# A change to a kernel

A Trainium2 kernel in raw Bass. Each change is traced through the code before it is run; then its result is given, and at the end why.

## The inputs

From the reference program:

~~~python
kernel_name = 'mk_xattn_ffn_d4_seqx_r8_6072d8'
~~~

The reference program's inputs, by name, type and shape:

~~~text
x: float32 [4, 512, 128]
ctx_1024: float32 [4, 32, 128]
mask_B_ik0: int32 [4]
mask_Bx1xSxS2_bk1: bool [4, 1, 512, 32]
L0_xattn_Wq: float32 [128, 512]
L0_xattn_Wk: float32 [128, 512]
L0_xattn_Wv: float32 [128, 512]
L0_xattn_Wo: float32 [512, 128]
L0_xattn_bo: float32 [128]
L0_ffn_gate_w: float32 [8, 128]
L0_ffn_gate_b: float32 [8]
L0_ffn_expert_bias: float32 [8]
L0_ffn_w1: float32 [8, 128, 512]
L0_ffn_b1: float32 [8, 512]
L0_ffn_w2: float32 [8, 512, 128]
L0_ffn_b2: float32 [8, 128]
L1_xattn_Wq: float32 [128, 128]
L1_xattn_Wk: float32 [128, 128]
L1_xattn_Wv: float32 [128, 128]
L1_xattn_Wo: float32 [128, 128]
L1_ffn_gate: float32 [128, 16]
L1_ffn_W1: float32 [16, 128, 256]
L1_ffn_b1: float32 [16, 256]
L1_ffn_W2: float32 [16, 256, 128]
L1_ffn_b2: float32 [16, 128]
L2_xattn_Wq: float32 [128, 128]
L2_xattn_bq: float32 [128]
L2_xattn_Wk: float32 [128, 128]
L2_xattn_bk: float32 [128]
L2_xattn_Wv: float32 [128, 128]
L2_xattn_bv: float32 [128]
L2_xattn_Wo: float32 [128, 128]
L2_xattn_bo: float32 [128]
L2_ffn_fast_b: float32 [16, 16]
L2_ffn_w_fc: float32 [512, 128]
L2_ffn_w_proj: float32 [128, 512]
L2_ffn_u: float32 [512, 16]
L2_ffn_v: float32 [16, 128]
L2_ffn_gate: float32 []
L3_xattn_Wq: float32 [128, 128]
L3_xattn_Wk: float32 [128, 128]
L3_xattn_Wv: float32 [128, 128]
L3_xattn_Wo: float32 [128, 128]
L3_ffn_signatures_raw: float32 [64, 128]
L3_ffn_knot_values: float32 [8]
L3_ffn_temperature: float32 [1]
L3_ffn_compress_w1: float32 [128, 32]
L3_ffn_compress_b1: float32 [32]
L3_ffn_compress_w2: float32 [32, 2]
L3_ffn_compress_b2: float32 [2]
L3_ffn_spline_w1: float32 [64, 2, 16]
L3_ffn_spline_b1: float32 [64, 16]
L3_ffn_spline_w2: float32 [64, 16, 1]
L3_ffn_spline_b2: float32 [64, 1]
L3_ffn_directions: float32 [64, 128]
L3_ffn_norm_gamma: float32 [128]
L3_ffn_norm_beta: float32 [128]
L3_ffn_output_scale: float32 [1]
~~~

## The kernel

This version passes the check below. Parts that the changes do not touch are left out, as marked.

~~~python
from contextlib import ExitStack
import concourse.bass as bass
from concourse import mybir
F32 = mybir.dt.float32
F32R = mybir.dt.float32r
U8 = mybir.dt.uint8
I32 = mybir.dt.int32
ALU = mybir.AluOpType
ACT = mybir.ActivationFunctionType
AX_X = mybir.AxisListType.X
P = 128
B, S, D = 4, 512, 128
W = S // P
# ... lines 14 to 18 left out
EPS = 1e-5
# ... lines 20 to 23 left out
KNOTS = 8
CL, TPC = 8, 8
NT = CL * TPC
T = B * W
# ... lines 28 to 31 left out
GRID = 16
TAB = 4 * GRID + 1 + D
COMP = 32
def build(nc, A, out):
    ctx = ExitStack()
    with ctx:
        def sb(name, cols, parts=P, dt=F32):
            return ctx.enter_context(nc.sbuf_tensor(name, [parts, cols], dt))
        def sem(name):
            return ctx.enter_context(nc.semaphore(name))
        x = sb("x", B * S)
        bank = [ctx.enter_context(nc.psum_tensor(f"bank{i}", [P, 512], F32)) for i in range(8)]
        xT_ps, s_ps, e_ps, o_ps, y_ps = bank[0], bank[2:4], bank[4:6], [bank[6], bank[1]], bank[7]
        ident = sb("ident", P)
        ones = sb("ones", P)
        onerow = sb("onerow", P, parts=1)
# ... lines 48 to 54 stand in the diff
        rstd = sb("rstd", W)
        nmr = sb("nmr", W)
        xn = sb("xn", S)
        ctxT = sb("ctxT", B * SK)
        peT = sb("peT", SK)
        hcT = sb("hcT", B * SK)
        ctxR = sb("ctxR", B * P)
# ... lines 62 to 81 left out
        aB = {2: VW0, 4: VW0, 6: sb("aB6", B * 512)}
# ... lines 83 to 94 left out
        xnT_all = sb("xnT_all", B * S)
# ... lines 96 to 110 left out
        before = sb("before", 16 * 16)
# ... lines 112 to 121 left out
        slots = sb("slots", 3 * T, dt=I32)
        esc = A0[0:1, 0:64 * 16]
        es_f = sb("es_f", 64, parts=1)
        es = sb("es", 64, parts=1, dt=I32)
# ... lines 126 to 145 left out
        raw = sb("raw", NT)
        sgq = sb("sgq", 2 * NT)
        rhs7 = sb("rhs7", CL + NT)
        csum = sb("csum", 2 * CL)
        cw1 = sb("cw1", COMP)
        cb1 = sb("cb1", 1, parts=COMP)
        cw2 = sb("cw2", 2, parts=COMP)
        cb2 = sb("cb2", 2)
        table = sb("table", TAB, parts=NT)
        knots = sb("knots", KNOTS)
        dknots = sb("dknots", KNOTS)
# ... lines 157 to 164 stand in the diff
        h7 = e_sb[0:COMP, 0:2 * S]
        comp7 = sb("comp7", T * 2)
        par7 = kB[:, 0:T * (TAB - D)]
        g7, g7b = (kB[:, T * (TAB - D) + i * T * GRID:T * (TAB - D) + (i + 1) * T * GRID] for i in range(2))
        mag7 = sb("mag7", T)
        y7 = h_sb[:, 0:B * S]
        xb7 = h_sb[:, B * S:2 * B * S]
        xn7 = vZ[:, 0:B * S]
# ... lines 173 to 183 left out
        s_var = sem("s_var")
        s_rstd = sem("s_rstd")
        s_xn = sem("s_xn")
        s_xT = sem("s_xT")
        s_xnT = sem("s_xnT")
# ... lines 189 to 195 left out
        s_pw = sem("s_pw")
# ... lines 197 to 205 left out
        s_on = sem("s_on")
# ... lines 207 to 209 left out
        s_res = sem("s_res")
# ... lines 211 to 231 left out
        s_yb = sem("s_yb")
        s_ys = [sem(f"s_ys{r}") for r in range(2)]
        s_gat = [sem(f"s_gat{b}") for b in range(B)]
        s_gad = sem("s_gad")
        s_h5, s_r5, s_q5 = sem("s_h5"), sem("s_r5"), sem("s_q5")
        s_sc, s_hc7, s_hg7, s_cp7, s_cb7, s_th7 = (sem(n) for n in (
            "s_sc", "s_hc7", "s_hg7", "s_cp7", "s_cb7", "s_th7"))
# ... lines 239 to 244 stand in the diff
        def one_bank(b):
# ... lines 246 to 251 stand in the diff
        att_before = {2: 0, 4: 4, 6: 8}
        moe_before = {1: 0, 3: 4}
        tile_before = {1: 0, 3: SLOT_TILES[1]}
        gather_before = {1: 0, 3: 16 * T * TOPK[1]}
        landed = {1: 16 * W * TOPK[1], 3: 16 * W * (TOPK[1] + TOPK[3])}
        def norm_no(l, b):
            return {(5, 0): 19, (4, 3): 20}.get((l, b), 4 * l + b)
        NSL = max(SLOT_TILES.values())
        xbuf = nc.dram_tensor("xbuf", (NSL * P, D), F32, kind="Internal").ap()
        ybuf = nc.dram_tensor("ybuf", (NSL * P, D), F32, kind="Internal").ap()
        def groups(buf):
            return buf.rearrange("(g w p) f -> p g w f", w=GT, p=P)
# ... lines 264 to 266 left out
        def _(sp):
# ... lines 268 to 316 left out
            load(s_c7, cw1[:, :], A["L3_ffn_compress_w1"])
            load(s_c7, cb1[:, :], A["cb1"])
            load(s_c7, cw2[:, :], A["L3_ffn_compress_w2"])
            load(s_c7, cb2[:, :], rows(A["L3_ffn_compress_b2"]))
            load(s_c7, table[:, :], A["table"])
            load(s_c7, knots[:, :], rows(A["L3_ffn_knot_values"]))
            load(s_c7, temp[:, 0:1], rows(A["L3_ffn_temperature"]))
# ... lines 324 to 359 left out
            for b in range(B):
                sp.wait_ge(s_o7, b + 1)
                sp.dma_start(out[b].rearrange("(w p) f -> p w f", p=P),
                             tile_of(y7, b, S).rearrange("p (w f) -> p w f", w=W)).then_inc(s_out, 16)
            sp.wait_ge(s_out, 16 * B)
        @block.gpsimd
        def _(pool):
            nc.gpsimd.memset(mhalf[:, :], -0.5).then_inc(s_set, 1)
            nc.gpsimd.memset(onerow[:, :], 1.0).then_inc(s_set, 1)
            nc.gpsimd.memset(ones[:, :], 1.0).then_inc(s_res, 1)
# ... lines 370 to 372 left out
            nc.gpsimd.memset(zero[:, :], 0.0).then_inc(s_set, 1)
            nc.gpsimd.memset(gsel[:, :], 0.0).then_inc(s_set, 1)
            pool.wait_ge(s_set, 7)
            pool.wait_ge(s_res, 1)
            def power(n):
                pool.wait_ge(s_var, n + 1)
# ... lines 379 to 385 stand in the diff
                pool.wait_ge(s_slot, 1 if l == 1 else 2)
                pool.wait_ge(s_zero, loads["s_zero"])
                for k in range(TOPK[l]):
                    for t in range(T):
                        c = k * T + t
                        nc.gpsimd.indirect_dma_start(xbuf[0:SLOT_TILES[l] * P], bass.IndirectOffsetOnAxis(slots[:, c:c + 1], 0), tile_of(xn_all, t), None).then_inc(s_sc_x, 16)
# ... lines 392 to 397 left out
            def add_bo(b):
                pool.wait_ge(s_xn, norm_no(4, b) + 1)
                nc.gpsimd.tensor_tensor(tile_of(x, b, S).rearrange("p (w f) -> p w f", w=W),
                                        tile_of(x, b, S).rearrange("p (w f) -> p w f", w=W),
                                        bo4[:, :].unsqueeze(1).to_broadcast([P, W, D]), ALU.add).then_inc(s_bo, 1)
            for n in range(2 * B):
                power(n)
            for l in MOE:
# ... lines 406 to 419 left out
                else:
                    power(norm_no(5, 0))
                    power(norm_no(4, 3))
                    add_bo(B - 1)
                    for n in range(21, 24):
                        power(n)
            for n in range(24, 32):
                power(n)
            pool.wait_ge(s_c7, loads["s_c7"])
            for b in range(B):
                pool.wait_ge(s_res, 21)
# ... lines 431 to 439 stand in the diff
            def bn(n, src):
                for w in range(W):
                    v.bn_stats(stats[:, w * 6:w * 6 + 6], src(w))
                dve.drain()
                if n:
                    dve.wait_ge(s_rstd, n)
                for w in range(W):
                    v.bn_aggr(mv[:, 2 * w:2 * w + 2], stats[:, w * 6:w * 6 + 6])
                dve.drain()
                v.tensor_scalar_add(veps[:, :], mv[:, 1:2 * W:2], EPS).then_inc(s_var, 1)
            def stats_of(n, b):
                dve.drain()
                bn(n, lambda w: tile_of(x, b * W + w))
            def normed(n, b, dst=None):
                dve.wait_ge(s_rstd, n + 1)
                if n:
                    dve.wait_ge(s_xT, n)
                for w in range(W):
                    i = v.tensor_scalar(tile_of(xn if dst is None else dst, w), tile_of(x, b * W + w), mv[:, 2 * w:2 * w + 1],
                                        rstd[:, w:w + 1], ALU.subtract, ALU.mult)
# ... lines 460 to 463 left out
            def add_y(layer, b):
# ... lines 465 to 469 left out
                v.tensor_tensor(tile_of(x, b, S), tile_of(x, b, S), y[:, :], ALU.add).then_inc(s_res, 1)
# ... lines 471 to 473 left out
            v.tensor_tensor(hcT[:, :].rearrange("p (b j) -> p b j", b=B), ctxT[:, :].rearrange("p (b j) -> p b j", b=B),
                            peT[:, :].unsqueeze(1).to_broadcast([P, B, SK]), ALU.add)
            v.tensor_copy(ctxR[:, :].rearrange("p (b r j) -> p b r j", b=B, r=HC),
                          ctxT[:, :].rearrange("p (b j) -> p b j", b=B).unsqueeze(2).to_broadcast([P, B, HC, SK])).then_inc(s_hc, 1)
# ... lines 478 to 496 left out
            def prepare(l):
# ... lines 498 to 503 left out
                if l == 4:
                    v.tensor_reduce(wqs[:, 0:1], wq[l][:, :], AX_X, ALU.add)
                    dve.drain()
                    v.tensor_tensor(wqs[:, 1:2], bq[:, :], wqs[:, 0:1], ALU.subtract)
                    dve.drain()
                    v.tensor_scalar(wqs[:, 0:1], wqs[:, 1:2], 1.0 / D, None, ALU.mult)
                    dve.drain()
                    v.tensor_scalar(wq[l][:, :], wq[l][:, :], wqs[:, 0:1], None, ALU.add)
                for b in range(B):
                    v.tensor_tensor(kB[:, b * 512:(b + 1) * 512].rearrange("p (h j) -> p h j", h=H),
                                    kT[:, b * SK:(b + 1) * SK].unsqueeze(1).to_broadcast([P, H, SK]),
                                    mask16[:, :].unsqueeze(2).to_broadcast([P, H, SK]), ALU.mult).then_inc(s_kB, 1)
                dve.wait_ge(s_v, i_l + 1)
                vb = vB[l][:, :].rearrange("p (t c) -> p t c", c=VC)
                v.tensor_tensor(vb[:, :, 0:HC * DH].rearrange("p t (h d) -> p t h d", h=HC),
                                bank[1][:, :].rearrange("p (t h d) -> p t h d", h=HC, d=DH),
                                mask4[:, :].unsqueeze(1).unsqueeze(3).to_broadcast([P, B * 4, HC, DH]), ALU.mult)
                v.tensor_copy(vb[:, :, HC * DH:VC], mask4[:, :].unsqueeze(1).to_broadcast([P, B * 4, HC])).then_inc(s_vB, 1)
            def ternary(wt, s0, parts):
# ... lines 523 to 525 left out
                v.tensor_reduce(sc5[:, s0:s0 + parts], ab[:, :].rearrange("p (c f) -> p c f", c=parts), AX_X, ALU.add)
# ... lines 527 to 532 left out
                for c in range(parts):
                    k = s0 + c
                    v.tensor_scalar(ab[:, c * n:(c + 1) * n], wt[:, c * n:(c + 1) * n], sc5[:, 4 + k:5 + k], sc5[:, k:k + 1], ALU.is_gt, ALU.mult)
                    v.tensor_scalar(t5[:, c * n:(c + 1) * n], wt[:, c * n:(c + 1) * n], sc5[:, 8 + k:9 + k], sc5[:, k:k + 1], ALU.is_lt, ALU.mult)
                dve.drain()
                v.tensor_tensor(ab[:, :], ab[:, :], t5[:, :], ALU.subtract).then_inc(s_pv, 1)
# ... lines 539 to 554 left out
            def prepare7():
                dve.wait_ge(s_c7, loads["s_c7"])
                v.tensor_scalar(sgq[:, 0:NT], raw[:, :], 0.3, None, ALU.is_gt)
                v.tensor_scalar(sgq[:, NT:2 * NT], raw[:, :], -0.3, None, ALU.is_lt)
                dve.drain()
                v.tensor_tensor(sgq[:, 0:NT], sgq[:, 0:NT], sgq[:, NT:2 * NT], ALU.subtract)
                dve.drain()
                v.tensor_tensor(sgq[:, 0:NT], sgq[:, 0:NT], raw[:, :], ALU.subtract)
                dve.drain()
                sigs = rhs7[:, CL:CL + NT]
                v.tensor_tensor(sigs, raw[:, :], sgq[:, 0:NT], ALU.add)
# ... lines 566 to 581 left out
                v.tensor_scalar(temp[:, 1:2], temp[:, 0:1], -1.0, None, ALU.mult).then_inc(s_pv, 1)
            wide = [P, 32, KW]
            def w_scores(b):
# ... lines 585 to 588 left out
                v.tensor_tensor(tile_of(p0, b % 2, 256).rearrange("p (g j) -> p g j", j=KW), s,
                                m0[:, :].unsqueeze(2).to_broadcast(wide), ALU.subtract).then_inc(s_sub0, 1)
            def w_probs(b):
# ... lines 592 to 597 left out
                v.tensor_tensor(e, e, r0[:, :].unsqueeze(2).to_broadcast(wide), ALU.mult).then_inc(s_p0, 1)
# ... lines 599 to 619 left out
            def max_sub(l, t):
# ... lines 621 to 634 left out
                v.tensor_tensor(tile_of(e_sb, t % 2, 512).rearrange("p (h j) -> p h j", h=H), s,
                                m.unsqueeze(2).to_broadcast([P, H, SK]), ALU.subtract).then_inc(s_sub, 1)
            def normalise(l, p):
# ... lines 638 to 645 left out
                v.tensor_tensor(tile_of(on, p % 2, 2 * P).rearrange("p (c h d) -> p c h d", c=8, h=HC),
                                o[:, :, 0:HC * DH].rearrange("p c (h d) -> p c h d", h=HC),
                                r.unsqueeze(3).to_broadcast([P, 8, HC, DH]), ALU.mult).then_inc(s_on, 1)
            def period(l, t):
                if 0 <= t + 1 < T:
                    max_sub(l, t + 1)
                if t >= 3 and t % 2 and t < T + 3:
                    normalise(l, (t - 3) // 2)
                if l == 2 and t in (3, 7):
                    b = (t + 5) // W
                    add_experts(1, b)
                    stats_of(norm_no(2, b), b)
                if l == 4 and t in (2, 6, 10):
                    b = (t + 2) // W
                    add_experts(3, b)
                    stats_of(norm_no(4, b), b)
                if l == 6 and t == 1:
                    stats_of(norm_no(6, 3), 3)
                if t >= 8 and t % W == 0 and t < 8 + T:
                    b = t // W - 2
                    add_y(l, b)
                    stats_of(norm_no(l + 1, b), b)
            def first_largest(one, vals, n):
                w_ = [P, T, n]
                most, first = gred[:, 0:T], gred[:, T:2 * T]
                v.tensor_reduce(most, vals, AX_X, ALU.max)
                dve.drain()
                v.tensor_tensor(one, vals, most.unsqueeze(2).to_broadcast(w_), ALU.is_equal)
                dve.drain()
                v.tensor_tensor(one, one, desc[:, 16 - n:16].unsqueeze(1).to_broadcast(w_), ALU.mult)
                dve.drain()
                v.tensor_reduce(first, one, AX_X, ALU.max)
                dve.drain()
                v.tensor_tensor(one, one, first.unsqueeze(2).to_broadcast(w_), ALU.is_equal)
                dve.drain()
            def gating(l):
# ... lines 682 to 703 left out
                v.tensor_tensor(three(gv), logit, most.unsqueeze(2).to_broadcast(w_), ALU.subtract).then_inc(s_gsub, 1)
# ... lines 705 to 736 left out
                for k_ in range(3):
                    v.tensor_reduce(gk[:, k_ * T:(k_ + 1) * T], three(slot_of[k_]), AX_X, ALU.add)
                dve.drain()
            def route(l):
# ... lines 741 to 746 left out
                v.tensor_tensor(over, total.unsqueeze(2).to_broadcast([P, E, 16]), full[:, :].unsqueeze(1).to_broadcast([P, E, 16]), ALU.is_gt)
                dve.drain()
                v.tensor_reduce(ntile[:, 0:E], over, AX_X, ALU.add)
                dve.drain()
                earlier = cmp_[:, 0:E * E].rearrange("p (e f) -> p e f", e=E)
                v.tensor_tensor(earlier, ntile[:, 0:E].unsqueeze(1).to_broadcast([P, E, E]),
                                before[:, :].rearrange("p (e f) -> p e f", e=16)[:, 0:E, 0:E], ALU.mult)
                dve.drain()
                v.tensor_reduce(first[:, 0:E], earlier, AX_X, ALU.add)
                dve.drain()
                v.tensor_tensor(ends[:, 0:E], first[:, 0:E], ntile[:, 0:E], ALU.add)
                v.tensor_scalar(base[:, 0:E], first[:, 0:E], float(P), -1.0, ALU.mult, ALU.add)
                dve.drain()
                at = slot_at[:, 0:T * E].rearrange("p (t e) -> p t e", e=E)
                v.tensor_tensor(at, rank, base[:, 0:E].unsqueeze(1).to_broadcast([P, T, E]), ALU.add)
                past = esc[:, 0:NS * E].rearrange("p (s e) -> p s e", e=E)
                v.tensor_tensor(past, number[:, 0:NS].unsqueeze(2).to_broadcast([1, NS, E]), ends[0:1, 0:E].unsqueeze(1).to_broadcast([1, NS, E]), ALU.is_ge)
# ... lines 764 to 766 left out
                v.tensor_reduce(es_f[:, 0:NS], past, AX_X, ALU.add)
                dve.drain()
                for k in range(K):
                    v.tensor_reduce(slot_f[:, k * T:(k + 1) * T], slot_of[k][:, 0:T * E].rearrange("p (t e) -> p t e", e=E), AX_X, ALU.add)
                v.tensor_scalar(es_f[:, 0:NS], es_f[:, 0:NS], float(E - 1), None, ALU.min)
# ... lines 772 to 838 left out
            stats_of(norm_no(2, 1), 1)
            for t in range(-1, 21):
                period(2, t)
# ... lines 842 to 852 left out
            for t in range(-1, 18):
                period(4, t)
            squares(0)
            squares(1)
            period(4, 20)
            for b in range(2):
                add_y(5, b)
                stats_of(24 + b, b)
                squares(b + 2)
            add_y(5, 2)
            stats_of(26, 2)
            add_y(5, 3)
            for t in range(-1, 21):
                period(6, t)
            def c7_(i):
                return c7[:, i * T * 8:(i + 1) * T * 8]
            def per_tile(i):
# ... lines 870 to 933 stand in the diff
            def half(buf, hf, n):
                return buf[:, hf * (T // 2) * n:(hf + 1) * (T // 2) * n].rearrange("p (w n) -> p w n", n=n)
            for hf in range(2):
                ws = slice(hf * T // 2, (hf + 1) * T // 2)
                wide = [P, T // 2, GRID]
                g, g2 = half(g7, hf, GRID), half(g7b, hf, GRID)
                dve.wait_ge(s_par, 4 * hf + 4)
                v.tensor_tensor(g, par[:, ws, 0:GRID], co[:, ws, 0:1].to_broadcast(wide), ALU.mult)
                v.tensor_tensor(g2, par[:, ws, GRID:2 * GRID], co[:, ws, 1:2].to_broadcast(wide), ALU.mult)
# ... lines 943 to 945 left out
                v.tensor_tensor(g, g, par[:, ws, 2 * GRID:3 * GRID], ALU.add)
                dve.drain()
                v.scalar_tensor_tensor(g, g, 0.0, par[:, ws, 3 * GRID:4 * GRID], ALU.max, ALU.mult)
                dve.drain()
                m = mag7[:, ws]
                v.tensor_reduce(m, g, AX_X, ALU.add)
                dve.drain()
                v.tensor_tensor(m, m, par[:, ws, 4 * GRID], ALU.add)
                dve.drain()
# ... lines 955 to 970 stand in the diff
                dve.wait_ge(s_xb, b + 1)
                v.tensor_tensor(y, y, tile_of(xb7, b, S), ALU.add).then_inc(s_o7, 1)
        @block.scalar
        def _(act):
            a = nc.scalar
            def copy_xT(n, dst):
                act.wait_ge(s_xT, n + 1)
                a.copy(dst, xT_ps[:, :]).then_inc(s_xnT, 1)
            def all_of(b):
                return tile_of(xnT_all, b, S)
            def w_exp(b):
                act.wait_ge(s_sub0, b + 1)
                p = tile_of(p0, b % 2, 256)
                a.activation(p, p, ACT.Exp, scale=DH0 ** -0.5).then_inc(s_exp0, 1)
            def w_copy(b):
                act.wait_ge(s_pP0, b + 1)
                a.copy(tile_of(pT0, b % 2, 512), e_ps[b % 2][0:64, :]).then_inc(s_pT0, 1)
# ... lines 988 to 1003 left out
            def normed(l, b):
                n = norm_no(l, b)
                act.wait_ge(s_rstd, n + 1)
                act.wait_ge(s_xT, n)
                dst = {3: tile_of(xn_all, b, S), 7: tile_of(xn7, b, S)}.get(l, xn)
                for w in range(W):
                    i = a.activation(tile_of(dst, w), tile_of(x, b * W + w), ACT.Identity, bias=nmr[:, w:w + 1], scale=rstd[:, w:w + 1])
                i.then_inc(s_xn, 1)
            def turned(l, b):
                n = norm_no(l, b)
                act.wait_ge(s_xT, n + 1)
                if l == 4:
                    a.activation(all_of(b), xT_ps[:, :], ACT.Identity, bias=ones[:, 0:1]).then_inc(s_xnT, 1)
                else:
                    a.copy(all_of(b), xT_ps[:, :]).then_inc(s_xnT, 1)
            def exp(l, t):
                act.wait_ge(s_sub, att_before[l] * W + t + 1)
                e = tile_of(e_sb, t % 2, 512)
                a.activation(e, e, ACT.Exp, scale=1.0 if l == 2 else DH ** -0.5).then_inc(s_exp, 1)
            def copy(l, t):
                act.wait_ge(s_e, att_before[l] * W + t + 1)
                a.copy(tile_of(eT, t % 2, 512), e_ps[t % 2][:, :]).then_inc(s_eT, 1)
            def copy_o(l, b):
                act.wait_ge(s_oP, att_before[l] + b + 1)
                a.copy(oT[:, :], y_ps[:, :]).then_inc(s_oT, 1)
            def copy_logits(b):
                act.wait_ge(s_g, B + b + 1)
                a.copy(lg3[:, b * 64:(b + 1) * 64], xT_ps[:, 0:64]).then_inc(s_lg, 1)
            def period(l, t):
                if l == 2 and t in (1, 5, 9):
                    turned(2, (t + 3) // W)
                if l == 6 and t == 4:
                    turned(6, 3)
                if t >= 11 and t % W == 3 and t < 11 + T and not (l == 4 and t == 11):
                    turned(l + 1, (t - 11) // W)
                if l == 4 and t == 10:
                    turned(5, 0)
                if l == 2 and t >= 13 and t % W == 1:
                    copy_logits((t - 13) // W)
                if 0 <= t < T:
                    copy(l, t)
                if 0 <= t + 1 < T:
                    exp(l, t + 1)
                if t >= 6 and t % W == 2 and t < 6 + T:
                    copy_o(l, (t - 6) // W)
                if l == 2 and t in (0, 4, 8):
                    normed(2, (t + 4) // W)
                if l == 4 and t in (2, 6, 10):
                    normed(4, (t + 2) // W)
                    turned(4, (t + 2) // W)
                if l == 6 and t == 2:
                    normed(6, 3)
                if t >= 9 and t % W == 1 and t < 9 + T:
                    normed(l + 1, (t - 9) // W)
            def prepare(l, stage):
                i_l = AL.index(l)
                if stage == 0:
# ... lines 1061 to 1063 left out
                    if l == 4:
                        a.activation(kT[:, :], bank[0][:, 0:P], ACT.Identity, bias=bk[:, 0:1]).then_inc(s_kT, 1)
                    else:
                        a.copy(kT[:, :], bank[0][:, 0:P]).then_inc(s_kT, 1)
                else:
                    b = stage - 1
                    act.wait_ge(s_a, 4 * i_l + b + 1)
                    a.copy(aB[l][:, b * 512:(b + 1) * 512], bank[b % 2][:, :]).then_inc(s_aB, 1)
            def moe(l):
                E, C = MOE[l]
                tb, R = tile_before[l], RING[l]
                def rows(s, u, early):
# ... lines 1076 to 1078 left out
                    a.copy(tile_of(xsT, u % 2), bank[4 + u % 2][:, 0:P]).then_inc(s_xc, 1)
                def relu(s, u, early):
# ... lines 1081 to 1083 left out
                    for c in range(C):
                        i = a.activation(hT[:, (u % 2) * 512 + c * P:(u % 2) * 512 + (c + 1) * P], bank[2 + u % 2][:, c * P:(c + 1) * P],
                                         ACT.Relu, bias=b1s[:, (u % R) * C + c:(u % R) * C + c + 1])
# ... lines 1087 to 1103 left out
            for t in range(-1, 26):
                period(2, t)
            act.wait_ge(s_gsub, 1)
            a.activation(gv[:, :], gv[:, :], ACT.Exp).then_inc(s_gexp, 1)
# ... lines 1108 to 1118 left out
            for t in range(-1, 18):
                period(4, t)
            relu5(0)
            for t in (18, 19):
                period(4, t)
            relu5(1)
            period(4, 21)
            relu5(2)
            period(4, 23)
            normed(6, 0)
            turned(6, 0)
            relu5(3)
            normed(6, 1)
            turned(6, 1)
            normed(6, 2)
            period(6, -1)
# ... lines 1135 to 1152 stand in the diff
                for w in range(2 * b, 2 * b + 2):
# ... lines 1154 to 1159 stand in the diff
            pe.wait_ge(s_c0, loads["s_c0"])
            pe.wait_ge(s_hc, 1)
            for c in range(4):
                i = mm(tile_of(bank[0], c), tile_of(wk0, c), hcT[:, :], start=True, stop=True)
            i.then_inc(s_pp, 1)
            for c in range(4):
                i = mm(tile_of(bank[1], c), tile_of(wv0, c), hcT[:, :], start=True, stop=True)
            i.then_inc(s_pp, 1)
            pe.wait_ge(s_pv, 1)
            for g in range(2):
                r = 64 * g
                for c in range(4):
                    i = mm(tile_of(bank[2 + g], c), wq0T[r:r + 64, c * P:(c + 1) * P], kT0[r:r + 64, c * P:(c + 1) * P],
# ... lines 1173 to 1176 left out
            for t in range(B * W):
                for c in range(4):
                    i = mm(tile_of(bank[4 + t // 4], t % 4)[0:64], vz[:, c, t, :], tile_of(wo0, c), start=(c == 0), stop=(c == 3))
                if t % 4 == 3:
                    i.then_inc(s_pp, 1)
            def transposes(n, src=None):
                pe.wait_ge(s_xn, n + 1)
                if not (isinstance(n, int) and n == 0):
                    pe.wait_ge(s_xnT, n)
# ... lines 1186 to 1188 left out
            def bias_then(layer):
                if layer in bo_row:
                    mm(y_ps[:, :], onerow[0:1, :], bo_row[layer][0:1, :], start=True, stop=False, skip_group_check=True)
            def y_matmul(layer, w, lhsT, rhs, first=True, last=True):
                biased = layer in bo_row
                return mm(tile_of(y_ps, w), lhsT, rhs, start=(first and not biased), stop=last, skip_group_check=biased)
            def w_scores(b):
                pe.wait_ge(s_xnT, b + 1)
                for w in range(W):
                    i = mm(s_ps[b % 2][:, w * 64:(w + 1) * 64], tile_of(xnT_all, b * W + w), A0[:, (b * W + w) * 64:(b * W + w + 1) * 64], start=True, stop=True)
# ... lines 1199 to 1204 left out
            def w_out(b):
                pe.wait_ge(s_res, b + 1)
# ... lines 1207 to 1211 left out
            def logits(l, b):
                E = MOE[l][0]
                pe.wait_ge(s_xnT, 4 * l + b + 1)
                for w in range(W):
                    t = b * W + w
                    i = mm(bank[1][:, t * E:(t + 1) * E] if l == 1 else xT_ps[:, w * E:(w + 1) * E], tile_of(xnT_all, t), gw[l][:, :], start=True, stop=True)
# ... lines 1218 to 1244 left out
            def turn_x(l, b):
                n = norm_no(l, b)
                src = {3: tile_of(xn_all, b, S), 7: tile_of(xn7, b, S)}.get(l, xn)
                pe.wait_ge(s_xn, n + 1)
                pe.wait_ge(s_xnT, n)
# ... lines 1250 to 1254 left out
            def scores(l, t):
                g = att_before[l] * W + t
                if t % W == 0:
                    pe.wait_ge(s_xnT, norm_no(l, t // W) + 1)
                if t >= 2:
                    pe.wait_ge(s_sub, g - 1)
                mm(s_ps[t % 2][:, :], tile_of(xnT_all, t), aB[l][:, (t // W) * 512:(t // W + 1) * 512], start=True, stop=True).then_inc(s_s, 1)
# ... lines 1262 to 1266 left out
            def outputs(l, t):
                p, at = t // 2, (t % 2) * 4 * VC
                pe.wait_ge(s_eT, att_before[l] * W + t + 1)
                if p >= 2:
                    pe.wait_ge(s_on, att_before[l] * 2 + p - 1)
                elif l == 6:
                    pe.wait_ge(s_res, res_before[6] + p)
                for c in range(4):
                    i = mm(o_ps[p % 2][:, at + c * VC:at + (c + 1) * VC],
# ... lines 1276 to 1278 left out
            def o_turn(l, b):
                pe.wait_ge(s_on, att_before[l] * 2 + 2 * b + 2)
                pe.wait_ge(s_res, b + (res_before[l] + 1))
# ... lines 1282 to 1289 left out
            def period(l, t):
                late = l == 4 and t in (2, 6, 10)
                if 0 <= t + 2 < T and not late:
                    scores(l, t + 2)
                if t >= 6 and t % W == 2 and t < 6 + T:
                    o_turn(l, (t - 6) // W)
                if 0 <= t < T:
                    e_turn(l, t)
                if t >= 7 and t % W == 3 and t < 7 + T:
                    project(l, (t - 7) // W)
                if 0 <= t - 1 < T:
                    outputs(l, t - 1)
                if l == 2 and t in (0, 4, 8):
                    turn_x(2, (t + 4) // W)
                if l == 6 and t == 3:
                    turn_x(6, 3)
                if t >= 10 and t % W == 2 and t < 10 + T:
                    turn_x(l + 1, (t - 10) // W)
                if l == 2 and t >= 12 and t % W == 0:
                    logits(3, (t - 12) // W)
                if late:
                    turn_x(4, (t + 2) // W)
                    scores(l, t + 2)
            def prepare(l, stage):
                i_l = AL.index(l)
                if stage == 0:
# ... lines 1316 to 1319 left out
                    mm(bank[0][:, 0:P], wk[l][:, :], ctxT[:, :], start=True, stop=True).then_inc(s_k, 1)
                    for b in range(B):
                        i = mm(tile_of(bank[1], b), tile_of(ctxR, b), wv[l][:, :], start=True, stop=(l != 4), skip_group_check=(l == 4))
                        if l == 4:
                            i = mm(tile_of(bank[1], b), onerow[0:1, :], bv_row[0:1, :], start=False, stop=True, skip_group_check=True)
                    i.then_inc(s_v, 1)
                else:
# ... lines 1327 to 1332 left out
                    mm(bank[b % 2][:, :], wq[l][:, :], kB[:, b * 512:(b + 1) * 512], start=True, stop=True).then_inc(s_a, 1)
            def prepare5(stage):
                if stage < 2:
# ... lines 1336 to 1342 left out
                    if stage == 1:
                        mm(bank[0][0:16, 0:P], fbT[:, :], v5[:, :], start=True, stop=True).then_inc(s_pp, 1)
                else:
                    pe.wait_ge(s_pv, 12)
                    mm(bank[1][:, :], t1[:, :], u5T[:, :], start=True, stop=True).then_inc(s_pp, 1)
            def ranks(l):
                E = MOE[l][0]
                pe.wait_ge(s_sel, 1 if l == 1 else 2)
                mm(bank[2][:, 0:(T + 1) * E], tri[:, :], gsel[:, 0:(T + 1) * E], start=True, stop=False, skip_group_check=True)
                for t in range(T):
                    i = mm(bank[2][:, (t + 1) * E:(T + 1) * E].rearrange("p (n e) -> p n e", e=E), ones[:, :],
                           gsel[:, t * E:(t + 1) * E].unsqueeze(1).to_broadcast([P, T - t, E]), start=False, stop=(t == T - 1), skip_group_check=True)
                i.then_inc(s_rank, 1)
            def moe(l):
# ... lines 1357 to 1365 left out
                def hidden(s, u, early):
# ... lines 1367 to 1370 left out
                    for c in range(C):
                        h = mm(tile_of(bank[2 + u % 2], c), w1s[:, (u % R) * n + c * P:(u % R) * n + (c + 1) * P], tile_of(xsT, u % 2), start=True, stop=True)
                    h.then_inc(s_hh, 1)
                def second(s, u, early):
# ... lines 1375 to 1378 left out
                    for c in range(C):
                        y = mm(bank[6 + u % 2][:, 0:P], hT[:, (u % 2) * 512 + c * P:(u % 2) * 512 + (c + 1) * P],
# ... lines 1381 to 1405 left out
            for t in range(-2, 25):
                period(2, t)
# ... lines 1408 to 1413 left out
            def hidden5(b):
                pe.wait_ge(s_xnT, norm_no(5, b) + 1)
                for c in range(4):
                    if b:
                        pe.wait_ge(s_r5, b * 4 + (c - 3))
                    mm(bank[2 + c][:, :], tile_of(wfcT, c), tile_of(xnT_all, b, S), start=True, stop=True).then_inc(s_h5, 1)
            def second5(b):
                pe.wait_ge(s_q5, b * 4 + 4)
                if b < 2:
                    pe.wait_ge(s_on, 4 * B - 1 + b)
                else:
                    pe.wait_ge(s_res, b + res_before[5])
                for w in range(W):
                    for c in range(4):
                        k = (b % 2) * 4 + c
                        i = mm(tile_of(o_ps[b % 2], w), h_sb[:, k * S + w * P:k * S + (w + 1) * P], tile_of(wpjT, c), start=(c == 0), stop=(c == 3))
                i.then_inc(s_y, 1)
            pe.wait_ge(s_aB, 8)
            for t in range(-2, 17):
                period(4, t)
            hidden5(0)
            period(4, 18)
            hidden5(1)
            period(4, 19)
            second5(0)
            hidden5(2)
            period(4, 22)
            second5(1)
            turn_x(6, 0)
            hidden5(3)
            second5(2)
            turn_x(6, 1)
            second5(3)
            pe.wait_ge(s_aB, 12)
            for t in range(-2, 0):
                period(6, t)
            turn_x(6, 2)
            for t in range(23):
                period(6, t)
            pe.wait_ge(s_c7, loads["s_c7"])
# ... lines 1454 to 1477 stand in the diff
                i.then_inc(s_ohP, 1)
            for b in range(B):
                pe.wait_ge(s_ohT, b + 1)
                for w in range(W):
                    t = b * W + w
                    i = mm(table_bank(t)[:, (t % 2) * TAB:(t % 2 + 1) * TAB], oneT7[:, (b % 2) * S + w * P:(b % 2) * S + (w + 1) * P], table[:, :], start=True, stop=True)
                    if w % 2:
                        i.then_inc(s_tb, 1)
def constants(np):
# ... lines 1487 to 1489 left out
    denom = np.power(f(10000.0), f(2.0) * np.arange(D // 2, dtype=f) / f(D))
    ang = pos / denom
    pe = np.zeros((SK, D), f)
# ... lines 1493 to 1498 left out
        "before": np.tile((e[None, :] < e[:, None]).astype(f).reshape(1, 256), (P, 1)),
# ... lines 1500 to 1508 left out
def kernel(**inputs):
# ... lines 1510 to 1523 left out
    A["ctxT"] = lay(I["ctx_1024"].reshape(B * SK, D).T)
# ... lines 1525 to 1537 left out
    for l, name in ((1, "L0_ffn_"), (3, "L1_ffn_")):
# ... lines 1539 to 1542 left out
        A[f"w2_{l}"] = lay(I[name + u + "2"].reshape(E, C, P, D).transpose(0, 2, 1, 3).reshape(E, P, C * D))
# ... lines 1544 to 1547 left out
    A["cb1"] = lay(I["L3_ffn_compress_b1"][:, None])
    A["table"] = lay(np.concatenate([I["L3_ffn_spline_w1"].reshape(NT, 2 * GRID), I["L3_ffn_spline_b1"],
                                     I["L3_ffn_spline_w2"].reshape(NT, GRID), I["L3_ffn_spline_b2"],
# ... lines 1551 to 1553 left out
    out = nc.dram_tensor("out_0", (B, S, D), F32, kind="ExternalOutput").ap()
# ... lines 1555 to 1557 left out
~~~

## The check

Each version is built for the chip and then run in the instruction-level simulator with its race detector on. The run must end, and the outputs must be finite and agree with the reference within bounds. A version can fail by a data race, a semaphore race, a deadlock, NaN or inf, wrong values, a read of memory that it has not written, or a refusal by the build. The simulator fills memory that was never written with NaN and refuses most reads of bytes that still belong to an earlier tile.

## Change 1, to the kernel above

~~~diff
--- before.py
+++ after.py
@@ -48,7 +48,7 @@
         mask16 = sb("mask16", H)
         mask4 = sb("mask4", HC)
         desc = sb("desc", 16)
-        mhalf = sb("mhalf", W)
+        mhalf = sb("mhalf", 2 * W)
         stats = sb("stats", W * 6)
         mv = sb("mv", W * 2)
         veps = sb("veps", W)
@@ -157,8 +157,11 @@
         temp = sb("temp", 2)
         oscale = sb("oscale", 1)
         gamma, beta = sb("gamma", P), sb("beta", P)
-        sc7 = aB[4][:, 0:T * (CL + NT)]
-        c7 = sb("c7", 12 * T * 8)
+        sc7 = aB[4][:, 0:T * NT]
+        c7 = sb("c7", 8 * T * 8)
+        part7 = xnT_all[:, 0:2 * (KNOTS - 1) * T * 8]
+        idx7 = sb("idx7", T * 8, dt=I32)
+        st7, mv7, ve7, rs7, nm7 = sb("st7", T * 6), sb("mv7", T * 2), sb("ve7", T), sb("rs7", T), sb("nm7", T)
         sel7 = wall[:, 0:T * NT]
         one7 = wall[:, T * NT:2 * T * NT]
         oneT7 = eT[0:NT, 0:2 * S]
@@ -239,6 +242,8 @@
         s_sg, s_ex, s_oh, s_ohP, s_ohT, s_tb, s_par, s_yd, s_o7 = (sem(n) for n in (
             "s_sg", "s_ex", "s_oh", "s_ohP", "s_ohT", "s_tb", "s_par", "s_yd", "s_o7"))
         s_xb = sem("s_xb")
+        s_ev = sem("s_ev")
+        s_n7 = sem("s_n7")
         s_out = sem("s_out")
         def tile_of(buf, i, n=P):
             return buf[:, i * n:(i + 1) * n]
@@ -246,6 +251,8 @@
             return bank[(0, 1, 6, 7)[b]]
         def table_bank(w):
             return bank[(2, 3, 4, 5, 0, 1, 6, 7)[w // 2]]
+        def hidden_bank(b):
+            return bank[(1, 6, 7, 0)[b]]
         def batch_of(b):
             return x[:, bass.ds(b * S, S)]
         res_before = {0: 0, 2: 4, 4: 8, 5: 12, 6: 16}
@@ -379,7 +386,7 @@
                 if n:
                     pool.wait_ge(s_xn, n)
                 nc.gpsimd.tensor_scalar(nmr[:, :], mv[:, 0:2 * W:2], -1.0, None, ALU.mult)
-                nc.gpsimd.tensor_tensor(rstd[:, :], veps[:, :], mhalf[:, :], ALU.pow).then_inc(s_pw, 1)
+                nc.gpsimd.tensor_tensor(rstd[:, :], veps[:, :], mhalf[:, 0:W], ALU.pow).then_inc(s_pw, 1)
                 pool.wait_ge(s_pw, n + 1)
                 nc.gpsimd.tensor_tensor(nmr[:, :], nmr[:, :], rstd[:, :], ALU.mult).then_inc(s_rstd, 1)
             def scatter(l):
@@ -431,9 +438,13 @@
                 nc.gpsimd.tensor_tensor(tile_of(xb7, b, S).rearrange("p (w f) -> p w f", w=W),
                                         tile_of(x, b, S).rearrange("p (w f) -> p w f", w=W),
                                         beta[:, :].unsqueeze(1).to_broadcast([P, W, D]), ALU.add).then_inc(s_xb, 1)
-            for b in range(B):
-                pool.wait_ge(s_var, 32 + b + 1)
-                nc.gpsimd.tensor_tensor(rstd[:, :], veps[:, :], mhalf[:, :], ALU.pow).then_inc(s_rstd, 1)
+            for hf in range(2):
+                h = slice(hf * T // 2, (hf + 1) * T // 2)
+                pool.wait_ge(s_var, 33 + hf)
+                nc.gpsimd.tensor_scalar(nm7[:, h], mv7[:, hf * T:(hf + 1) * T:2], -1.0, None, ALU.mult)
+                nc.gpsimd.tensor_tensor(rs7[:, h], ve7[:, h], mhalf[:, :], ALU.pow).then_inc(s_pw, 1)
+                pool.wait_ge(s_pw, 33 + hf)
+                nc.gpsimd.tensor_tensor(nm7[:, h], nm7[:, h], rs7[:, h], ALU.mult).then_inc(s_rstd, 1)
         @block.vector
         def _(dve):
             v = nc.vector
@@ -870,64 +881,63 @@
                 return c7_(i).rearrange("p (w n) -> p w n", w=T)
             def calibrate(dst, fl):
                 idx, low, dif, t = c7_(4), c7_(5), c7_(6), c7_(7)
-                v.tensor_scalar(idx, fl, 1.0, None, ALU.is_ge)
-                for k in range(2, KNOTS - 1):
-                    dve.drain()
-                    v.scalar_tensor_tensor(idx, fl, float(k), idx, ALU.is_ge, ALU.add)
+                n = T * 8
+                v.tensor_copy(idx7[:, :], fl)
+                dve.drain()
+                v.scalar_tensor_tensor(low, idx7[:, :], float(KNOTS - 2), fl, ALU.min, ALU.is_gt)
+                dve.drain()
+                v.scalar_tensor_tensor(idx, idx7[:, :], float(KNOTS - 2), low, ALU.min, ALU.subtract)
                 dve.drain()
                 v.tensor_tensor(t, fl, idx, ALU.subtract)
-                v.tensor_scalar(low, idx, 0.0, knots[:, 0:1], ALU.is_equal, ALU.mult)
-                v.tensor_scalar(dif, idx, 0.0, dknots[:, 0:1], ALU.is_equal, ALU.mult)
-                for k in range(1, KNOTS - 1):
-                    u = 8 + 2 * (k % 2)
-                    v.tensor_scalar(c7_(u), idx, float(k), knots[:, k:k + 1], ALU.is_equal, ALU.mult)
-                    v.tensor_scalar(c7_(u + 1), idx, float(k), dknots[:, k:k + 1], ALU.is_equal, ALU.mult)
-                    dve.drain()
-                    v.tensor_tensor(low, low, c7_(u), ALU.add)
-                    v.tensor_tensor(dif, dif, c7_(u + 1), ALU.add)
+                for k in range(KNOTS - 1):
+                    v.tensor_scalar(part7[:, k * n:(k + 1) * n], idx, float(k), knots[:, k:k + 1], ALU.is_equal, ALU.mult)
+                for k in range(KNOTS - 1):
+                    v.tensor_scalar(part7[:, (KNOTS - 1 + k) * n:(KNOTS + k) * n], idx, float(k), dknots[:, k:k + 1], ALU.is_equal, ALU.mult)
+                dve.drain()
+                v.tensor_reduce(low, part7[:, 0:(KNOTS - 1) * n].rearrange("p (k n) -> p n k", k=KNOTS - 1), AX_X, ALU.add)
+                v.tensor_reduce(dif, part7[:, (KNOTS - 1) * n:2 * (KNOTS - 1) * n].rearrange("p (k n) -> p n k", k=KNOTS - 1), AX_X, ALU.add)
                 dve.drain()
                 v.tensor_tensor(t, t, dif, ALU.mult)
                 dve.drain()
                 v.tensor_tensor(dst, t, low, ALU.add)
                 dve.drain()
             n_sc = CL + NT
-            def scaled(b):
+            def cluster_scores(b):
                 dve.wait_ge(s_sc, b + 1)
-                v.tensor_scalar(tile_of(sc7, b, W * n_sc), s_ps[b % 2][:, 0:W * n_sc], temp[:, 1:2], 88.0, ALU.mult, ALU.min).then_inc(s_sg, 1)
-            def sigmoid(b):
-                s = tile_of(sc7, b, W * n_sc)
-                dve.wait_ge(s_ex, b + 1)
-                v.tensor_scalar(s, s, 1.0, None, ALU.add)
-                dve.drain()
-                v.reciprocal(s, s)
-                dve.drain()
-                v.tensor_scalar(s, s, float(KNOTS - 1), None, ALU.mult)
-            for b in range(B):
-                scaled(b)
-                sigmoid(b)
+                v.tensor_scalar(per_tile(0)[:, b * W:(b + 1) * W], bank[2 + b][:, 0:W * n_sc].rearrange("p (w n) -> p w n", w=W)[:, :, 0:CL],
+                                temp[:, 1:2], 88.0, ALU.mult, ALU.min).then_inc(s_sg, 1)
+            def sigmoid(buf, count):
+                dve.wait_ge(s_ex, count)
+                v.tensor_scalar(buf, buf, 1.0, None, ALU.add)
+                dve.drain()
+                v.reciprocal(buf, buf)
+                dve.drain()
+                v.tensor_scalar(buf, buf, float(KNOTS - 1), None, ALU.mult)
+                dve.drain()
+            cluster_scores(3)
+            sigmoid(c7_(0), 1)
+            dve.wait_ge(s_hc7, B)
+            calibrate(c7_(1), c7_(0))
+            dve.wait_ge(s_cp7, B)
+            v.tensor_tensor(comp7[:, :].rearrange("p (w i) -> p w i", w=T), bank[2][:, 0:2 * T].rearrange("p (w i) -> p w i", w=T),
+                            cb2[:, :].unsqueeze(1).to_broadcast([P, T, 2]), ALU.add).then_inc(s_cb7, 1)
+            first_largest(per_tile(2), per_tile(1), CL)
+            dve.wait_ge(s_ev, B)
+            v.tensor_tensor(sel7[:, :].rearrange("p (w c t) -> p w c t", w=T, t=TPC),
+                            sc7[:, :].rearrange("p (w c t) -> p w c t", w=T, t=TPC),
+                            per_tile(2).unsqueeze(3).to_broadcast([P, T, CL, TPC]), ALU.mult)
             dve.drain()
-            sc = sc7[:, :].rearrange("p (w n) -> p w n", w=T)
-            v.tensor_copy(per_tile(0), sc[:, :, 0:CL])
+            v.tensor_reduce(per_tile(0), sel7[:, :].rearrange("p (w c t) -> p w t c", w=T, t=TPC), AX_X, ALU.add)
             dve.drain()
-            calibrate(c7_(1), c7_(0))
-            first_largest(per_tile(2), per_tile(1), CL)
-            sel = sel7[:, :].rearrange("p (w t c) -> p w t c", w=T, t=TPC)
-            for t in range(TPC):
-                v.tensor_tensor(sel[:, :, t], sc[:, :, CL:].rearrange("p w (c t) -> p w t c", t=TPC)[:, :, t], per_tile(2), ALU.mult)
-            dve.drain()
-            v.tensor_reduce(c7_(0), sel7[:, :].rearrange("p (n c) -> p n c", c=CL), AX_X, ALU.add)
-            dve.drain()
+            v.tensor_scalar(c7_(0), c7_(0), temp[:, 1:2], 88.0, ALU.mult, ALU.min).then_inc(s_sg, 1)
+            sigmoid(c7_(0), 2)
             calibrate(c7_(1), c7_(0))
             first_largest(per_tile(3), per_tile(1), TPC)
             for b in range(B):
-                for w in range(b * W, (b + 1) * W):
-                    i = v.tensor_tensor(one7[:, w * NT:(w + 1) * NT].rearrange("p (c t) -> p c t", t=TPC),
-                                        per_tile(2)[:, w].unsqueeze(2).to_broadcast([P, CL, TPC]),
-                                        per_tile(3)[:, w].unsqueeze(1).to_broadcast([P, CL, TPC]), ALU.mult)
-                i.then_inc(s_oh, 1)
-            dve.wait_ge(s_cp7, B)
-            v.tensor_tensor(comp7[:, :].rearrange("p (w i) -> p w i", w=T), bank[1][:, 0:2 * T].rearrange("p (w i) -> p w i", w=T),
-                            cb2[:, :].unsqueeze(1).to_broadcast([P, T, 2]), ALU.add).then_inc(s_cb7, 1)
+                ws = slice(b * W, (b + 1) * W)
+                v.tensor_tensor(one7[:, b * W * NT:(b + 1) * W * NT].rearrange("p (w c t) -> p w c t", w=W, t=TPC),
+                                per_tile(2)[:, ws].unsqueeze(3).to_broadcast([P, W, CL, TPC]),
+                                per_tile(3)[:, ws].unsqueeze(2).to_broadcast([P, W, CL, TPC]), ALU.mult).then_inc(s_oh, 1)
             dve.wait_ge(s_th7, 1)
             par = par7[:, :].rearrange("p (w n) -> p w n", w=T)
             co = comp7[:, :].rearrange("p (w i) -> p w i", w=T)
@@ -955,16 +965,19 @@
                 v.tensor_scalar(m, m, oscale[:, 0:1], None, ALU.mult)
                 dve.drain()
                 for w in range(hf * T // 2, (hf + 1) * T // 2):
-                    i = v.scalar_tensor_tensor(tile_of(y7, w), table_bank(w)[:, (w % 2) * TAB + TAB - D:(w % 2 + 1) * TAB],
-                                               mag7[:, w:w + 1], tile_of(xn7, w), ALU.mult, ALU.add)
+                    v.scalar_tensor_tensor(tile_of(y7, w), table_bank(w)[:, (w % 2) * TAB + TAB - D:(w % 2 + 1) * TAB],
+                                           mag7[:, w:w + 1], tile_of(xn7, w), ALU.mult, ALU.add)
+                dve.drain()
+                for w in range(hf * T // 2, (hf + 1) * T // 2):
+                    v.bn_stats(st7[:, w * 6:w * 6 + 6], tile_of(y7, w))
+                dve.drain()
+                for w in range(hf * T // 2, (hf + 1) * T // 2):
+                    v.bn_aggr(mv7[:, 2 * w:2 * w + 2], st7[:, w * 6:w * 6 + 6])
+                dve.drain()
+                v.tensor_scalar_add(ve7[:, ws], mv7[:, hf * T + 1:(hf + 1) * T:2], EPS).then_inc(s_var, 1)
             for b in range(B):
                 y = tile_of(y7, b, S)
-                dve.drain()
-                bn(32 + b, lambda w: tile_of(y, w))
-                dve.wait_ge(s_rstd, 33 + b)
-                for w in range(W):
-                    v.tensor_scalar(tile_of(y, w), tile_of(y, w), mv[:, 2 * w:2 * w + 1], rstd[:, w:w + 1], ALU.subtract, ALU.mult)
-                dve.drain()
+                dve.wait_ge(s_n7, b + 1)
                 y3 = y.rearrange("p (w f) -> p w f", w=W)
                 v.tensor_tensor(y3, y3, gamma[:, :].unsqueeze(1).to_broadcast([P, W, D]), ALU.mult)
                 dve.drain()
@@ -1135,18 +1148,24 @@
             turned(6, 2)
             for t in range(24):
                 period(6, t)
+            def tile_scores(b):
+                act.wait_ge(s_sg, b + 1)
+                a.copy(sc7[:, b * W * NT:(b + 1) * W * NT].rearrange("p (w n) -> p w n", w=W),
+                       bank[2 + b][:, 0:W * (CL + NT)].rearrange("p (w n) -> p w n", w=W)[:, :, CL:]).then_inc(s_ev, 1)
             act.wait_ge(s_c7, loads["s_c7"])
+            act.wait_ge(s_sg, B)
+            a.activation(c7[:, 0:T * 8], c7[:, 0:T * 8], ACT.Exp).then_inc(s_ex, 1)
             for b in range(B):
-                act.wait_ge(s_sg, b + 1)
-                e = tile_of(sc7, b, W * (CL + NT))
-                a.activation(e, e, ACT.Exp).then_inc(s_ex, 1)
+                tile_scores(b)
             for b in range(B):
                 act.wait_ge(s_hc7, b + 1)
                 if b >= 2:
                     act.wait_ge(s_cp7, b - 1)
-                a.activation(tile_of(h7, b % 2, S), bank[4 + b][0:COMP, :], ACT.Gelu, bias=cb1[:, 0:1]).then_inc(s_hg7, 1)
+                a.activation(tile_of(h7, b % 2, S), hidden_bank(b)[0:COMP, :], ACT.Gelu, bias=cb1[:, 0:1]).then_inc(s_hg7, 1)
             act.wait_ge(s_cb7, 1)
             a.activation(comp7[:, :], comp7[:, :], ACT.Tanh).then_inc(s_th7, 1)
+            act.wait_ge(s_sg, B + 1)
+            a.activation(c7[:, 0:T * 8], c7[:, 0:T * 8], ACT.Exp).then_inc(s_ex, 1)
             for b in range(B):
                 act.wait_ge(s_ohP, b + 1)
                 a.copy(tile_of(oneT7, b % 2, S), one_bank(b)[0:NT, :]).then_inc(s_ohT, 1)
@@ -1154,6 +1173,11 @@
                     act.wait_ge(s_tb, w + 1)
                     a.copy(par7[:, 2 * w * (TAB - D):(2 * w + 2) * (TAB - D)].rearrange("p (w n) -> p w n", w=2),
                            table_bank(2 * w)[:, 0:2 * TAB].rearrange("p (w n) -> p w n", w=2)[:, :, 0:TAB - D]).then_inc(s_par, 1)
+            for b in range(B):
+                act.wait_ge(s_rstd, 33 + b // 2)
+                for w in range(b * W, (b + 1) * W):
+                    i = a.activation(tile_of(y7, w), tile_of(y7, w), ACT.Identity, bias=nm7[:, w:w + 1], scale=rs7[:, w:w + 1])
+                i.then_inc(s_n7, 1)
         @block.tensor
         def _(pe):
             mm = nc.tensor.matmul
@@ -1454,24 +1478,22 @@
             n = CL + NT
             for b in range(B):
                 pe.wait_ge(s_xnT, b + 29)
-                if b >= 2:
-                    pe.wait_ge(s_sg, b - 1)
-                for w in range(W):
-                    i = mm(s_ps[b % 2][:, w * n:(w + 1) * n], tile_of(xnT_all, b * W + w), rhs7[:, :], start=True, stop=True)
+                for w in range(W):
+                    i = mm(bank[2 + b][:, w * n:(w + 1) * n], tile_of(xnT_all, b * W + w), rhs7[:, :], start=True, stop=True)
                 i.then_inc(s_sc, 1)
-                if b == B - 1:
+                if b == 2:
                     pe.wait_ge(s_res, 21)
-                mm(bank[4 + b][0:COMP, :], cw1[:, :], tile_of(xnT_all, b, S), start=True, stop=True).then_inc(s_hc7, 1)
+                mm(hidden_bank(b)[0:COMP, :], cw1[:, :], tile_of(xnT_all, b, S), start=True, stop=True).then_inc(s_hc7, 1)
+            pe.wait_ge(s_ev, 1)
             for b in range(B):
                 pe.wait_ge(s_hg7, b + 1)
                 for w in range(W):
                     t = b * W + w
-                    i = mm(bank[1][:, 2 * t:2 * t + 2], h7[:, (b % 2) * S + w * P:(b % 2) * S + (w + 1) * P], cw2[:, :], start=True, stop=True)
+                    i = mm(bank[2][:, 2 * t:2 * t + 2], h7[:, (b % 2) * S + w * P:(b % 2) * S + (w + 1) * P], cw2[:, :], start=True, stop=True)
                 i.then_inc(s_cp7, 1)
+            pe.wait_ge(s_cb7, 1)
             for b in range(B):
                 pe.wait_ge(s_oh, b + 1)
-                if b == 1:
-                    pe.wait_ge(s_cb7, 1)
                 for w in range(W):
                     t = b * W + w
                     i = nc.tensor.transpose(one_bank(b)[0:NT, w * P:(w + 1) * P], one7[:, t * NT:(t + 1) * NT], ident[:, :])
~~~

### Trace

1. The diff, in order.
- `mhalf` goes from 4 to 8 columns.
- `sc7` shrinks to 16·64 = 1024 columns of `aB[4]`, `c7` to 8·128 = 1024. New: `part7` (1792 columns of `xnT_all`), `idx7` (int32), and `st7, mv7, ve7, rs7, nm7`.
- New semaphores `s_ev`, `s_n7`. New `hidden_bank`: banks 1, 6, 7, 0.
- `power` slices `mhalf[:, 0:W]`. The GpSimd tail makes two half passes into `rs7` and `nm7`.
- Vector: `calibrate` is rewritten, `scaled` becomes `cluster_scores`, `sigmoid` takes a buffer and a count, `comp7` reads bank 2, and the one-hot and final normalisation are restructured.
- Scalar: Exp runs once on the cluster scores and once on the tile scores, `tile_scores` evacuates banks 2 to 5, and the final normalisation moves here.
- TensorE: scores go to `bank[2 + b]`, hidden to `hidden_bank(b)`, compress output to bank 2, with a new wait on `s_ev` and the wait on `s_cb7` moved ahead of the one-hot loop.

2. `mhalf`: `memset(mhalf[:, :], -0.5)` covers all 8 columns, and `pool.wait_ge(s_set, 7)` precedes the powers. `mhalf[:, 0:W]` matches `veps` at 4 columns, and the tail's `rs7[:, h]` has 8. This one closes.

3. Views: `part7` ends at 2·7·128 = 1792, inside the 2048 columns of `xnT_all`. Could the Vector engine overwrite `xnT_all` while TensorE still reads it? The first `calibrate` follows `dve.wait_ge(s_hc7, B)`. The fourth hidden matmul comes after every score matmul on TensorE, and the Trainium skill's TensorE page says that matmuls complete in program order. All readers are therefore finished, so that wait closes the question.

4. Score banks: batches 0 to 3 write banks 2, 3, 4, 5, each with 4·72 = 288 fp32 columns, under 512. The old users are `s_ps` and `e_ps`. TensorE's `period(6, t)` runs to t = 22 first. `outputs(6, 15)` waits `s_eT`, which follows the copy out of `e_ps`, and those copies depend on the exponentials that follow the reads of `s_ps`. The banks are free.

5. Hidden banks: batch 0 uses bank 1 and batch 1 bank 6, both `o_ps`; `o_turn` waited `s_on` for every normalise. Batch 2 uses bank 7, `y_ps`, after `pe.wait_ge(s_res, 21)`. Batch 3 uses bank 0 after `s_xnT` reaches 32, when the last copy from `xT_ps` is complete. No conflict appears.

6. `s_sg`, traced on both sides. The Vector engine's old code incremented it in `for b in range(B): scaled(b)`, giving 4. That loop is removed. In its place stand the definition of `cluster_scores(b)`, ending `.then_inc(s_sg, 1)`, and the single unindented call `cluster_scores(3)`. Is there another call for b = 0, 1, 2? The name is new, so any call must be a plus line. The hunk header gives 63 new lines and the 63 shown account for all of them; no other hunk names it. No left-out line can hold such a call.

7. Can `s_sg` hold earlier increments? The passing code waited `s_sg >= b + 1` for the first scaled batch, and 1 was meant to be met by that batch, so the count starts at 0 here. The only other increment in the new code is the tile-score line `v.tensor_scalar(c7_(0), c7_(0), temp[:, 1:2], 88.0, ALU.mult, ALU.min).then_inc(s_sg, 1)`, further down the same queue.

8. Run by values. TensorE issues the four score groups and `s_sc` reaches 4. The Vector engine passes `dve.wait_ge(s_sc, 4)`, reads bank 5, writes columns 12·8 to 16·8 of `c7_(0)`, and `s_sg` becomes 1. It then enters `sigmoid(c7_(0), 1)` and stops at `dve.wait_ge(s_ex, 1)`.

9. Scalar side: after `s_c7` it executes `act.wait_ge(s_sg, B)`, which asks for 4. Only after that comes the Exp that increments `s_ex` to 1. `s_sg` is 1, and its next increment lies behind the Vector engine's wait on `s_ex`. Could another engine supply either count? `s_ex` is incremented only by the two Exp activations on the Scalar queue, and both are behind its wait. The two queues wait on each other permanently: the Vector engine for `s_ex` = 1, the Scalar engine for `s_sg` = 4.

10. Could columns 0 to 95 of `c7_(0)`, never written, be read first? Their first readers are the Exp over `c7[:, 0:T * 8]`, behind the `s_sg` wait, and the add in `sigmoid`, behind the `s_ex` wait. Neither instruction starts, so no unwritten read occurs before the stall.

11. The other queues follow. TensorE finishes the hidden matmuls and stops at `pe.wait_ge(s_ev, 1)`, since `tile_scores` is behind the Scalar wait. GpSimd stops at `pool.wait_ge(s_var, 33)`, and the sync queue stops at `s_o7`. Nothing remains that can move.

12. Remaining places, briefly. `mv7[:, hf*T:(hf+1)*T:2]` has 8 entries and `ve7`'s odd slice 17, 19, …, 31 also has 8. Final `y7` reads follow `s_rstd` 33 and 34, then `s_n7`. The 4-D broadcasts in `sel7` and `one7` agree in shape: [P, 16, 8, 8] and [P, 4, 8, 8]. `tensor_copy` into int32 followed by the min/compare correction gives a floor under either rounding. These are beyond the point of the stall.

13. Weighing: the missing calls for batches 0, 1 and 2 leave `s_sg` at 1 against a wait for 4 on every schedule, and that wait guards every read of the unwritten columns. No race was found earlier. The forecast is a deadlock between the Vector and Scalar queues at `s_ex` and `s_sg`.

Verdict before the run: it deadlocks (chance of passing: 3 in 100).

### Result

The version deadlocked.

~~~text
DeadlockException: Deadlock detected!
simulate(): machine quiescent with 20 timeline(s) still parked — deadlock:
  core 0 I-240: parked on SemWait { wait: SyncWait { sync_type: semaphore, id: 192, ant_name: Some("s_o7"), wait_mode: sem_ge_imm, wait_value: Some(1), wait_reg: None }, receive_overhead_ns: 0 }
  core 0 I-3337: parked on SemWait { wait: SyncWait { sync_type: semaphore, id: 185, ant_name: Some("s_ex"), wait_mode: sem_ge_imm, wait_value: Some(1), wait_reg: None }, receive_overhead_ns: 7 }
  core 0 I-4394: parked on SemWait { wait: SyncWait { sync_type: semaphore, id: 184, ant_name: Some("s_sg"), wait_mode: sem_ge_imm, wait_value: Some(4), wait_reg: None }, receive_overhead_ns: 8 }
  core 0 I-6362: parked on SemWait { wait: SyncWait { sync_type: semaphore, id: 194, ant_name: Some("s_ev"), wait_mode: sem_ge_imm, wait_value: Some(1), wait_reg: None }, receive_overhead_ns: 12 }
[cut]
~~~

## Trying a fix

Steps 6 to 9 found this fault: I-4394 is the Scalar wait for `s_sg` at 4, I-3337 the Vector wait for `s_ex` at 1. Only `cluster_scores(3)` is called; the repair must call all four batches before `sigmoid`. The message is cut.

~~~diff
--- before.py
+++ after.py
@@ -915,5 +915,6 @@
                 v.tensor_scalar(buf, buf, float(KNOTS - 1), None, ALU.mult)
                 dve.drain()
-            cluster_scores(3)
+            for b in range(B):
+                cluster_scores(b)
             sigmoid(c7_(0), 1)
             dve.wait_ge(s_hc7, B)
~~~

Four calls raise `s_sg` to 4 and write all 128 columns of `c7_(0)`, so the first Exp runs and raises `s_ex` to 1. The tile-score line then makes the fifth count, matching `act.wait_ge(s_sg, B + 1)`. No buffer grows. The risk lies in the code beyond the stall, which now runs for the first time: aliases of `xnT_all` and `aB[4]`, and bank 2 reused after `s_ev`. Their printed waits appear sufficient, so a pass is likely. Chance of passing: 91 in 100.

The patched version passed the check.

The run confirms that four increments of `s_sg` release both queues, and that the code past the stall passes the check; the patched version was not run on a chip. The patch cures the fault: the missing counts and columns are supplied and no wait is loosened. It gives up no printed part of the change. The definition of `VW0`, the buffer behind `aB[4]`, is left out, so for that alias only the run, and not the printed lines, supports the try. Lowering the Scalar wait instead would let the first Exp read unwritten columns.

## Why change 1 failed

The deciding rule comes from the code: where each increment adds 1, a wait for 4 needs four increments that can run before it. Before the change, the loop over `scaled(b)` and `sigmoid(b)` kept it, with one increment per batch, and Scalar's own loop waited for `b + 1` before each Exp, so the count of every such wait could be reached.

A chip would hang as well (not run): the Trainium skill's page on debugging hangs lists an unsatisfiable set of semaphore waits as a usual cause of kernel hangs.

The trace in hindsight. Step 6 decided it, by recounting the hunk and finding one call. Steps 8 and 9 turned that into the mutual wait.

Step 7 inferred from the passing code that `s_sg` starts this phase at 0. The message fits that: the wait for 4 stayed parked after the one increment. Step 11's stops at `s_ev` and `s_o7` are confirmed; its GpSimd stop on `s_var` does not appear in the printed part of the message.

Step 12 looked past the stall, where the failing run settled nothing; the patched version ran that code and passed. The slice with entries 17 to 31 that the step gives to `ve7` is a slice of `mv7`, whose values go into `ve7`. Step 2 leaned on left-out lines for some of the seven `s_set` increments. The trace named no second fault, and the run showed none.

To carry over. When a loop that increments a semaphore is replaced by a function with separate calls, count the calls that actually stand in the new code against each wait's value. Check also that every increment a wait counts can run before anything which depends on that wait.
